# Two-block attention kernel: layer-0 low-part subtraction moved to the Pool engine with its start-up order rearranged, and layer-1 query PSUM copies redistributed between Vector and Scalar

A Trainium2 kernel in raw Bass, reviewed for correctness before it was run.

## The reference

~~~python
import numpy as np
import jax
import jax.numpy as jnp
def _softmax(x, axis=-1):
    return jax.nn.softmax(x, axis=axis)
def _gelu(x):
    return jax.nn.gelu(x, approximate=True)
def _silu(x):
    return jax.nn.silu(x)
def _sigmoid(x):
    return jax.nn.sigmoid(x)
def _layernorm(x, axis=-1, eps=1e-05):
    m = jnp.mean(x, axis=axis, keepdims=True)
    v = jnp.var(x, axis=axis, keepdims=True)
    return (x - m) / jnp.sqrt(v + eps)
def _scatter_add(tgt, idx, src, axis=0):
    return tgt.at[idx].add(src)
def _segment_sum(src, seg, n):
    return jax.ops.segment_sum(src, seg, n)
kernel_name = 'mk_cond_seq_d2_seqx_r8_f9d781'
def setup_inputs(seed: int=0):
    np.random.seed(seed)
    _w = jnp.asarray
    def _rec_inputs():
        import jax
        import jax.numpy as jnp
        _rk = jax.random.key(seed)
        x = -0.0003929 + 0.9999 * jax.random.normal(jax.random.fold_in(_rk, 1), (4, 256, 256), jnp.float32)
        _lenS = 256 - jax.random.randint(jax.random.fold_in(_rk, 7), (4,), 0, max(1, 256 // 4) + 1, jnp.int32)
        _lenS2 = 256 - jax.random.randint(jax.random.fold_in(_rk, 8), (4,), 0, max(1, 256 // 4) + 1, jnp.int32)
        pos_BxS = jnp.broadcast_to(jnp.arange(256, dtype=jnp.int32), (4, 256))
        cond_2048 = 0.00782532 + 1.00527 * jax.random.normal(jax.random.fold_in(_rk, 12), (4, 256), jnp.float32)
        return (x, pos_BxS, cond_2048)
    x, pos_BxS, cond_2048 = _rec_inputs()
    def _L0_cond_setup():
        import jax, jax.numpy as jnp
        import numpy as np
        HIDDEN, NQ, NKV, HD, INTER = (256, 8, 1, 32, 1024)
        B, S = (4, 256)
        EPS = 1e-06
        ROPE_BASE = 10000.0
        def ada_rms(x, t, w, tw):
            n = x * jax.lax.rsqrt(jnp.mean(jnp.square(x), axis=-1, keepdims=True) + EPS)
            scale = t @ tw.T
            return n * (w * (1.0 + scale))[:, None, :]
        def apply_rope(x, pos_ids):
            half = HD // 2
            inv_freq = 1.0 / ROPE_BASE ** (jnp.arange(0, HD, 2, dtype=jnp.float32) / HD)
            ang = pos_ids.astype(jnp.float32)[:, :, None] * inv_freq
            cos = jnp.concatenate([jnp.cos(ang), jnp.cos(ang)], axis=-1)[:, None]
            sin = jnp.concatenate([jnp.sin(ang), jnp.sin(ang)], axis=-1)[:, None]
            x1, x2 = (x[..., :half], x[..., half:])
            rot = jnp.concatenate([-x2, x1], axis=-1)
            return x * cos + rot * sin
        key = jax.random.key(seed)
        ks = jax.random.split(key, 12)
        f32 = jnp.float32
        inp = {'x': jax.random.normal(ks[0], (B, S, HIDDEN), f32), 'pos_ids': jnp.broadcast_to(jnp.arange(S, dtype=jnp.int32), (B, S)), 'time_emb': jax.random.normal(ks[1], (B, HIDDEN), f32), 'ln1_w': jnp.ones((HIDDEN,), f32), 'ln1_tw': jax.random.normal(ks[2], (HIDDEN, HIDDEN), f32) * 0.02, 'ln2_w': jnp.ones((HIDDEN,), f32), 'ln2_tw': jax.random.normal(ks[3], (HIDDEN, HIDDEN), f32) * 0.02, 'Wq': jax.random.normal(ks[4], (NQ * HD, HIDDEN), f32) * 0.02, 'Wk': jax.random.normal(ks[5], (NKV * HD, HIDDEN), f32) * 0.02, 'Wv': jax.random.normal(ks[6], (NKV * HD, HIDDEN), f32) * 0.02, 'Wo': jax.random.normal(ks[7], (HIDDEN, NQ * HD), f32) * 0.02, 'Wg': jax.random.normal(ks[8], (INTER, HIDDEN), f32) * 0.02, 'Wu': jax.random.normal(ks[9], (INTER, HIDDEN), f32) * 0.02, 'Wd': jax.random.normal(ks[10], (HIDDEN, INTER), f32) * 0.02}
        return inp
    _L0_cond_all = _L0_cond_setup()
    _L0_cond_in = {k: v for k, v in _L0_cond_all.items() if k in ('ln1_w', 'ln1_tw', 'ln2_w', 'ln2_tw', 'Wq', 'Wk', 'Wv', 'Wo', 'Wg', 'Wu', 'Wd')}
    del _L0_cond_all
    def _L1_cond_setup():
        import jax, jax.numpy as jnp
        import numpy as np
        D_MODEL = 256
        N_HEADS = 16
        N_KV_HEADS = 4
        HEAD_DIM = D_MODEL // N_HEADS
        N_GROUPS = N_HEADS // N_KV_HEADS
        BLOCK_SIZE = 128
        WINDOW = 32
        GLOBAL_EVERY = 64
        LATENT = 64
        ROPE_THETA = 10000.0
        LN_EPS = 1e-05
        def _rope_tables(T, dtype):
            freqs = 1.0 / ROPE_THETA ** (jnp.arange(0, HEAD_DIM, 2, dtype=jnp.float32) / HEAD_DIM)
            emb = jnp.arange(T, dtype=jnp.float32)[:, None] * freqs[None, :]
            cos = jnp.concatenate([jnp.cos(emb), jnp.cos(emb)], axis=-1).astype(dtype)
            sin = jnp.concatenate([jnp.sin(emb), jnp.sin(emb)], axis=-1).astype(dtype)
            return (cos, sin)
        def _rotate_half(x):
            h = x.shape[-1] // 2
            return jnp.concatenate([-x[..., h:], x[..., :h]], axis=-1)
        def _sparse_mask(T):
            idx = jnp.arange(T)
            blk = idx // BLOCK_SIZE
            future_block = blk[None, :] > blk[:, None]
            outside_window = jnp.abs(idx[None, :] - idx[:, None]) > WINDOW
            global_visible = jnp.broadcast_to((idx % GLOBAL_EVERY == 0)[None, :], (T, T))
            return outside_window & ~global_visible | future_block
        key = jax.random.key(seed)
        ks = jax.random.split(key, 9)
        B, T = (2, 256)
        s = 0.02
        return {'x': jax.random.normal(ks[0], (B, T, D_MODEL), jnp.float32), 't_emb': jax.random.normal(ks[1], (B, D_MODEL), jnp.float32), 'W_ada': jax.random.normal(ks[2], (2 * D_MODEL, D_MODEL), jnp.float32) * s, 'b_ada': jnp.zeros((2 * D_MODEL,), jnp.float32), 'Wq': jax.random.normal(ks[3], (N_HEADS * HEAD_DIM, D_MODEL), jnp.float32) * s, 'Wkd': jax.random.normal(ks[4], (LATENT, D_MODEL), jnp.float32) * s, 'Wku': jax.random.normal(ks[5], (N_KV_HEADS * HEAD_DIM, LATENT), jnp.float32) * s, 'Wvu': jax.random.normal(ks[6], (N_KV_HEADS * HEAD_DIM, LATENT), jnp.float32) * s, 'Wo': jax.random.normal(ks[7], (D_MODEL, N_HEADS * HEAD_DIM), jnp.float32) * s}
    _L1_cond_all = _L1_cond_setup()
    _L1_cond_in = {k: v for k, v in _L1_cond_all.items() if k in ('W_ada', 'b_ada', 'Wq', 'Wkd', 'Wku', 'Wvu', 'Wo')}
    del _L1_cond_all
    return {'x': x, 'pos_BxS': pos_BxS, 'cond_2048': cond_2048, 'L0_cond_ln1_w': _L0_cond_in['ln1_w'], 'L0_cond_ln1_tw': _L0_cond_in['ln1_tw'], 'L0_cond_ln2_w': _L0_cond_in['ln2_w'], 'L0_cond_ln2_tw': _L0_cond_in['ln2_tw'], 'L0_cond_Wq': _L0_cond_in['Wq'], 'L0_cond_Wk': _L0_cond_in['Wk'], 'L0_cond_Wv': _L0_cond_in['Wv'], 'L0_cond_Wo': _L0_cond_in['Wo'], 'L0_cond_Wg': _L0_cond_in['Wg'], 'L0_cond_Wu': _L0_cond_in['Wu'], 'L0_cond_Wd': _L0_cond_in['Wd'], 'L1_cond_W_ada': _L1_cond_in['W_ada'], 'L1_cond_b_ada': _L1_cond_in['b_ada'], 'L1_cond_Wq': _L1_cond_in['Wq'], 'L1_cond_Wkd': _L1_cond_in['Wkd'], 'L1_cond_Wku': _L1_cond_in['Wku'], 'L1_cond_Wvu': _L1_cond_in['Wvu'], 'L1_cond_Wo': _L1_cond_in['Wo']}
def reference(x, pos_BxS, cond_2048, L0_cond_ln1_w, L0_cond_ln1_tw, L0_cond_ln2_w, L0_cond_ln2_tw, L0_cond_Wq, L0_cond_Wk, L0_cond_Wv, L0_cond_Wo, L0_cond_Wg, L0_cond_Wu, L0_cond_Wd, L1_cond_W_ada, L1_cond_b_ada, L1_cond_Wq, L1_cond_Wkd, L1_cond_Wku, L1_cond_Wvu, L1_cond_Wo):
    import jax
    import jax.numpy as jnp
    def _L0_cond_ref(x, pos_ids, time_emb, ln1_w, ln1_tw, ln2_w, ln2_tw, Wq, Wk, Wv, Wo, Wg, Wu, Wd):
        import jax, jax.numpy as jnp
        import numpy as np
        HIDDEN, NQ, NKV, HD, INTER = (256, 8, 1, 32, 1024)
        B, S = (4, 256)
        EPS = 1e-06
        ROPE_BASE = 10000.0
        def ada_rms(x, t, w, tw):
            n = x * jax.lax.rsqrt(jnp.mean(jnp.square(x), axis=-1, keepdims=True) + EPS)
            scale = t @ tw.T
            return n * (w * (1.0 + scale))[:, None, :]
        def apply_rope(x, pos_ids):
            half = HD // 2
            inv_freq = 1.0 / ROPE_BASE ** (jnp.arange(0, HD, 2, dtype=jnp.float32) / HD)
            ang = pos_ids.astype(jnp.float32)[:, :, None] * inv_freq
            cos = jnp.concatenate([jnp.cos(ang), jnp.cos(ang)], axis=-1)[:, None]
            sin = jnp.concatenate([jnp.sin(ang), jnp.sin(ang)], axis=-1)[:, None]
            x1, x2 = (x[..., :half], x[..., half:])
            rot = jnp.concatenate([-x2, x1], axis=-1)
            return x * cos + rot * sin
        b, s, _ = x.shape
        g = NQ // NKV
        res = x
        h = ada_rms(x, time_emb, ln1_w, ln1_tw)
        q = (h @ Wq.T).reshape(b, s, NQ, HD).transpose(0, 2, 1, 3)
        k = (h @ Wk.T).reshape(b, s, NKV, HD).transpose(0, 2, 1, 3)
        v = (h @ Wv.T).reshape(b, s, NKV, HD).transpose(0, 2, 1, 3)
        q = apply_rope(q, pos_ids)
        k = apply_rope(k, pos_ids)
        qg = q.reshape(b, NKV, g, s, HD)
        scores = jnp.einsum('bkgsd,bktd->bkgst', qg, k) / jnp.sqrt(jnp.float32(HD))
        attn = jax.nn.softmax(scores, axis=-1)
        ctx = jnp.einsum('bkgst,bktd->bkgsd', attn, v)
        ctx = ctx.reshape(b, NQ, s, HD).transpose(0, 2, 1, 3).reshape(b, s, NQ * HD)
        x = res + ctx @ Wo.T
        res = x
        h = ada_rms(x, time_emb, ln2_w, ln2_tw)
        mlp = jax.nn.silu(h @ Wg.T) * (h @ Wu.T) @ Wd.T
        return res + mlp
    def _L1_cond_ref(x, t_emb, W_ada, b_ada, Wq, Wkd, Wku, Wvu, Wo):
        import jax, jax.numpy as jnp
        import numpy as np
        D_MODEL = 256
        N_HEADS = 16
        N_KV_HEADS = 4
        HEAD_DIM = D_MODEL // N_HEADS
        N_GROUPS = N_HEADS // N_KV_HEADS
        BLOCK_SIZE = 128
        WINDOW = 32
        GLOBAL_EVERY = 64
        LATENT = 64
        ROPE_THETA = 10000.0
        LN_EPS = 1e-05
        def _rope_tables(T, dtype):
            freqs = 1.0 / ROPE_THETA ** (jnp.arange(0, HEAD_DIM, 2, dtype=jnp.float32) / HEAD_DIM)
            emb = jnp.arange(T, dtype=jnp.float32)[:, None] * freqs[None, :]
            cos = jnp.concatenate([jnp.cos(emb), jnp.cos(emb)], axis=-1).astype(dtype)
            sin = jnp.concatenate([jnp.sin(emb), jnp.sin(emb)], axis=-1).astype(dtype)
            return (cos, sin)
        def _rotate_half(x):
            h = x.shape[-1] // 2
            return jnp.concatenate([-x[..., h:], x[..., :h]], axis=-1)
        def _sparse_mask(T):
            idx = jnp.arange(T)
            blk = idx // BLOCK_SIZE
            future_block = blk[None, :] > blk[:, None]
            outside_window = jnp.abs(idx[None, :] - idx[:, None]) > WINDOW
            global_visible = jnp.broadcast_to((idx % GLOBAL_EVERY == 0)[None, :], (T, T))
            return outside_window & ~global_visible | future_block
        B, T, C = x.shape
        proj = t_emb @ W_ada.T + b_ada
        scale, shift = (proj[:, :C], proj[:, C:])
        mu = jnp.mean(x, axis=-1, keepdims=True)
        var = jnp.mean(jnp.square(x - mu), axis=-1, keepdims=True)
        h = (x - mu) * jax.lax.rsqrt(var + LN_EPS)
        h = h * (1.0 + scale[:, None, :]) + shift[:, None, :]
        q = (h @ Wq.T).reshape(B, T, N_HEADS, HEAD_DIM).transpose(0, 2, 1, 3)
        c_kv = h @ Wkd.T
        k = (c_kv @ Wku.T).reshape(B, T, N_KV_HEADS, HEAD_DIM).transpose(0, 2, 1, 3)
        v = (c_kv @ Wvu.T).reshape(B, T, N_KV_HEADS, HEAD_DIM).transpose(0, 2, 1, 3)
        cos, sin = _rope_tables(T, x.dtype)
        cos, sin = (cos[None, None], sin[None, None])
        q = q * cos + _rotate_half(q) * sin
        k = k * cos + _rotate_half(k) * sin
        k_exp = jnp.repeat(k, N_GROUPS, axis=1)
        v_exp = jnp.repeat(v, N_GROUPS, axis=1)
        mask = _sparse_mask(T)
        scores = jnp.einsum('bhtd,bhsd->bhts', q, k_exp) / jnp.sqrt(jnp.asarray(HEAD_DIM, x.dtype))
        scores = jnp.where(mask[None, None], jnp.asarray(-jnp.inf, x.dtype), scores)
        attn = jax.nn.softmax(scores, axis=-1)
        y = jnp.einsum('bhts,bhsd->bhtd', attn, v_exp)
        out = y.transpose(0, 2, 1, 3).reshape(B, T, C) @ Wo.T
        return x + out
    x = _L0_cond_ref(x, pos_BxS, cond_2048, L0_cond_ln1_w, L0_cond_ln1_tw, L0_cond_ln2_w, L0_cond_ln2_tw, L0_cond_Wq, L0_cond_Wk, L0_cond_Wv, L0_cond_Wo, L0_cond_Wg, L0_cond_Wu, L0_cond_Wd)
    x = _L1_cond_ref(x, cond_2048, L1_cond_W_ada, L1_cond_b_ada, L1_cond_Wq, L1_cond_Wkd, L1_cond_Wku, L1_cond_Wvu, L1_cond_Wo)
    return x
_drawn_inputs = setup_inputs
def setup_inputs(seed=0):
    import zlib
    import numpy as np
    out = dict(_drawn_inputs(seed))
    spreads = {'L0_cond_ln1_w': (1.0, 0.6), 'L0_cond_ln2_w': (1.0, 0.6), 'L1_cond_b_ada': (0.0, 0.8)}
    factors = {'cond_2048': 3.047,
     'L0_cond_ln1_tw': 8.0,
     'L0_cond_ln2_tw': 3.263,
     'L0_cond_Wq': 8.0,
     'L0_cond_Wk': 8.0,
     'L0_cond_Wv': 7.672,
     'L0_cond_Wo': 8.0,
     'L1_cond_W_ada': 8.0,
     'L1_cond_Wq': 8.0,
     'L1_cond_Wkd': 8.0,
     'L1_cond_Wku': 8.0,
     'L1_cond_Wvu': 8.0,
     'L1_cond_Wo': 8.0}
    for name, (base, spread) in spreads.items():
        noise = np.random.default_rng([zlib.crc32(name.encode()), seed]).standard_normal(out[name].shape)
        drawn = base * np.exp(spread * noise) if base else spread * noise
        out[name] = jnp.asarray(drawn.astype(out[name].dtype))
    for name, factor in factors.items():
        out[name] = (out[name] * factor).astype(out[name].dtype)
    return out
~~~

## The kernel before

This version passed the check below.

Parts that the change does not touch are left out, as marked.

~~~python
from contextlib import ExitStack
import numpy as np
import concourse.bass as bass
from concourse import mybir
ALU = mybir.AluOpType
ACT = mybir.ActivationFunctionType
AX_X = mybir.AxisListType.X
F32 = mybir.dt.float32
F32R = mybir.dt.float32r
BF16 = mybir.dt.bfloat16
I32 = mybir.dt.int32
P = 128
B, S, C = 4, 256, 256
RING = 8
NT = B * S // P
HALVES = S // P
CF = C // P
H0, D0 = 8, 32
QK0 = (H0 + 1) * D0
INTER = 1024
NI = INTER // P
EPS0 = 1e-6
H1, D1, G1 = 16, 16, 4
LATENT = 64
KV1 = G1 * D1
EPS1 = 1e-5
BLOCK, WINDOW, GLOBAL_EVERY = 128, 32, 64
MASKED = -1e30
QUERIES = [(0, 128), (128, 176), (176, 256)]
KEYS = [
# ... lines 31 to 35 left out
KCOL = [0, 128, 128 + 37]
WIDE = 162
TWO_PI = 2.0 * np.pi
ROUND = 1.5 * 2.0 ** 23
# ... lines 40 to 42 left out
PI_SAFE = 3.1415925
# ... lines 44 to 75 left out
def build_two_blocks(nc, d, out):
    with ExitStack() as ctx:
        def sb(name, shape, dt=F32):
            return ctx.enter_context(nc.sbuf_tensor(name, shape, dt))
        def sem(name):
            return ctx.enter_context(nc.semaphore(name))
        bank = [ctx.enter_context(nc.psum_tensor(f"bank{i}", [P, 512], F32)) for i in range(8)]
# ... lines 83 to 166 left out
        v1 = [[v1_rooms[3 * b + c][0][:, v1_rooms[3 * b + c][1] * V1W:(v1_rooms[3 * b + c][1] + 1) * V1W] for c in range(3)] for b in range(B)]
        qT1 = qT[:, :, :, :]
        ld_cond = sem("ld_cond"); ld_x = [sem(f"ld_x{i}") for i in range(2)]; ld_xt = [sem(f"ld_xt{b}") for b in range(B)]; ld_tab = sem("ld_tab")
        ld_qkv = sem("ld_qkv"); ld_wo0 = sem("ld_wo0"); ld_mlp = [sem(f"ld_mlp{i}") for i in range(2)]
        ld_cond2 = sem("ld_cond2"); ld_l1 = sem("ld_l1"); ld_id = sem("ld_id"); stored = sem("stored")
        const_ready = sem("const_ready")
        split_w = sem("split_w")
        cond1_done = sem("cond1_done"); cond2_done = sem("cond2_done")
        s_ready = sem("s_ready")
        sumsq_done = sem("sumsq_done"); meansq_done = sem("meansq_done"); rstd_done = sem("rstd_done")
        prep = sem("prep")
        trig_done = sem("trig_done"); table_ready = sem("table_ready")
        hT_ready = sem("hT_ready"); qkv_done = sem("qkv_done"); v0_done = sem("v0_done")
        rope_mul = sem("rope_mul"); rope_add = sem("rope_add"); hi_done = sem("hi_done"); lo_done = sem("lo_done")
        qk_turned = sem("qk_turned"); qT_act = sem("qT_act"); qT_dve = sem("qT_dve"); kT_done = sem("kT_done")
        s_done = sem("s_done"); max_done = sem("max_done"); max_hi = sem("max_hi"); max_split = sem("max_split")
        mt_done = sem("mt_done"); mt_copied = sem("mt_copied"); m_rows = [sem(f"m_rows{i}") for i in range(2)]
        st_done = sem("st_done"); exp_done = sem("exp_done"); pv_done = sem("pv_done")
        recip_done = sem("recip_done"); ctx_done = sem("ctx_done"); ct_done = sem("ct_done"); ctxT_done = sem("ctxT_done")
        wo_done = sem("wo_done"); x1_done = sem("x1_done")
        xn_done = sem("xn_done"); xnT_done = sem("xnT_done"); hhi_done = sem("hhi_done"); hlo_done = sem("hlo_done")
        gate_done = sem("gate_done"); up_done = sem("up_done"); silu_done = sem("silu_done"); prod_done = sem("prod_done")
        acthi_done = sem("acthi_done"); actlo_done = sem("actlo_done"); down_done = sem("down_done"); x2_done = sem("x2_done")
        bn_done = sem("bn_done"); mv_done = sem("mv_done"); ln_done = sem("ln_done"); lnT_done = sem("lnT_done"); h1_done = sem("h1_done")
        c_done = sem("c_done"); cT_done = sem("cT_done"); kv_done = sem("kv_done"); v1_done = sem("v1_done"); kmul_done = sem("kmul_done")
        kadd_done = sem("kadd_done"); khi_done = sem("khi_done"); klo_done = sem("klo_done"); k1_turned = sem("k1_turned"); kT1_act = sem("kT1_act"); kT1_dve = sem("kT1_dve")
        q1_done = sem("q1_done"); q1mul = sem("q1mul"); q1add = sem("q1add"); q1hi = sem("q1hi"); q1lo = sem("q1lo")
        q1_turned = sem("q1_turned"); qT1_act = sem("qT1_act"); qT1_dve = sem("qT1_dve")
        k_ones = sem("k_ones"); v1_filled = sem("v1_filled"); sums_copied = sem("sums_copied"); tok_done = sem("tok_done")
        S_UNITS = [8, 12]
        ST_UNITS = 8
        def s_unit(layer, b, u):
            return (0 if layer == 0 else B * S_UNITS[0]) + b * S_UNITS[layer] + u
        def st_unit(layer, b, i):
            return layer * B * ST_UNITS + b * ST_UNITS + i
        def turn(layer, b):
            return layer * B + b
        def kT1_copied(n):
            b, c = divmod(n, 3)
            return (kT1_act, b + 1) if c == 1 else (kT1_dve, 2 * b + 1 + c // 2)
        def rows_moved(n):
            return 16 * (n // 2 + 1) if n < B else 16 * (B // 2 + 2 * ((n - B) // 2 + 1))
        BANK_S, BANK_ST, BANK_PV, BANK_CT, BANK_MISC = (0, 1), (2, 3), (4, 5), 6, 7
        SLOTS = B * ST_UNITS
        PV_LAG = 2
        AT_TURN_MAX, AT_COPY_MAX = 4 - ST_UNITS, 5 - ST_UNITS
        AT_SUMS, AT_TOK, AT_NORM = (7, 11), (8, 12), (9, 13)
        AT_TURN, AT_CTXT, AT_OUT, AT_RESIDUAL, AT_SQUARES, AT_SECOND = 14, 15, 16, 17, 18, 19
        AT_COND2, AT_VECTORS = 21, 22
        AT_SCALE_XN, AT_TURN_XN, AT_H_HI, AT_H_LO = (23, 23, 28, 28), (24, 25, 29, 30), (25, 26, 30, 31), (26, 27, 31, 32)
        def ready(slot, slots):
            return [t for t, at in enumerate(slots) if at == slot]
        def due(slot, offset):
            b, rest = divmod(slot - offset, ST_UNITS)
            return [b] if rest == 0 and 0 <= b < B else []
        EARLY = ({5: 2, 6: 3, 7: 3}, {2: 2, 3: 2, 4: 3, 5: 3, 6: 2})
        FIRST = (1, 2)
        def early_units(layer, t):
            first = sum(n for at, n in EARLY[layer].items() if at < t)
            return range(first, first + EARLY[layer].get(t, 0))
        def score_units(layer, slot):
            per = S_UNITS[layer]
            upto = lambda n: min(B * per, (n + 13) * per // ST_UNITS, per + FIRST[layer] + 2 * (n + 1))
            return [divmod(g, per) for g in range(upto(slot - 1) if slot >= 0 else per, upto(slot))]
        BANK_XN = (0, 1, 0, 1, 6, 7, 6, 7)
        BANK_Q1 = (0, 7, 6, 7, 6, 7, 6, 6)
        block = ctx.enter_context(nc.Block())
        @block.sync
        def _(sp):
            def load(dst, name, done, pat=None, **kw):
                src = d[name]
                sp.dma_start(dst, src.rearrange(pat, **kw) if pat else src).then_inc(done, 16)
            load(cond_t[:], "cond_t", ld_cond, "(f p) b -> p f b", p=P)
            load(ln_w[:], "ln_w", ld_cond)
            load(tw1, "tw1", ld_cond, "(f p) o -> p f o", p=P)
            for b in range(B):
                sp.dma_start(hT[:, :, b * S:(b + 1) * S], d["x_t"].rearrange("(f p) t -> p f t", p=P)[:, :, b * S:(b + 1) * S]).then_inc(ld_xt[b], 16)
                if b == 0:
# ... lines 245 to 255 left out
            for layer in range(2):
                for b in range(B):
                    sp.wait_ge(mt_copied, turn(layer, b) + 1)
                    rows = max_rows[:, turn(layer, b) % 2, :].bitcast(F32)
                    if layer == 0:
                        sp.dma_start(qT[3 * D0:3 * D0 + 2, b, :, :].bitcast(F32), rows[0:2 * H0, :]).then_inc(m_rows[b % 2], 16)
                        continue
                    for par in range(2):
                        at = 64 * par + 3 * D1
                        sp.dma_start(qT1[at:at + 2, b, :, :].bitcast(F32),
                                     rows[H1 * par:H1 * par + H1, :]).then_inc(m_rows[b % 2], 16)
            for b in range(B):
                sp.wait_ge(x1_done, turn(1, b) + 1)
                sp.dma_start(out.rearrange("b (h p) f -> b p h f", p=P)[b], x[:, 2 * b:2 * b + 2, :]).then_inc(stored, 16)
            sp.wait_ge(stored, 16 * B)
        @block.gpsimd
        def _(pool):
            pool.memset(minus_half[:], -0.5).then_inc(const_ready, 1)
            pool.memset(v0[:, :, D0:2 * D0], 1.0).then_inc(const_ready, 1)
            pool.wait_ge(ld_id, 48)
            pool.tensor_scalar(ident_r[:], ident[:], 1.0, 1.0, ALU.mult, ALU.mult).then_inc(const_ready, 1)
            for i in range(2):
                pool.tensor_scalar(k_parts[:, i, 3 * D0:4 * D0].rearrange("p (a c) -> p a c", a=2),
                                   ones2[:, :].unsqueeze(1).broadcast_to([P, 2, D1]), 1.0, 1.0,
                                   ALU.mult, ALU.mult).then_inc(k_ones, 1)
            pool.wait_ge(const_ready, 2)
            for i in range(2):
                pool.wait_ge(meansq_done, i + 1)
                pool.tensor_tensor(rstd[:, 0, 4 * i:4 * i + 4], meansq[:, 0, 4 * i:4 * i + 4], minus_half[:, 0:4], ALU.pow).then_inc(rstd_done, 1)
            pool.tensor_scalar(ident_b[:], ident[:], 1.0, 1.0, ALU.mult, ALU.mult).then_inc(const_ready, 1)
            pool.tensor_scalar(mask_b[:], mask_f, 1.0, 1.0, ALU.mult, ALU.mult).then_inc(const_ready, 1)
            for t in range(NT):
                n = t % 2
                pool.wait_ge(rope_mul, t + 1)
                if t >= 2:
                    pool.wait_ge(lo_done, t - 1)
                    pool.wait_ge(hi_done, t - 1)
                pool.tensor_tensor(roped[:, n, :], rope_c[:, n, :], rope_s[:, n, :], ALU.add).then_inc(rope_add, 1)
            chunks = [(d[("w_g", "w_u")[g]][f * P:(f + 1) * P, :], w_gu_hi[:, g, f, :], w_gu_lo[:, g, f, :])
                      for g in range(2) for f in range(CF)]
            chunks += [(d["w_d"][n * 512:(n + 1) * 512, :].rearrange("(j p) o -> p j o", p=P),
                        w_d_hi[:, 4 * n:4 * n + 4, :], w_d_lo[:, 4 * n:4 * n + 4, :]) for n in range(2)]
            def load_chunk(n):
                dst = stage[:, n % 2, :] if n < 2 * CF else stage[:, n % 2, :].rearrange("p (j o) -> p j o", o=C)
                pool.dma_start(dst, chunks[n][0]).then_inc(ld_mlp[n % 2], 16)
            def split_chunk(n):
                _, hi, lo = chunks[n]
                src = stage[:, n % 2, :] if n < 2 * CF else stage[:, n % 2, :].rearrange("p (j o) -> p j o", o=C)
                pool.wait_ge(ld_mlp[n % 2], 16 * (n // 2 + 1))
                pool.tensor_scalar(hi, src, 1.0, 1.0, ALU.mult, ALU.mult).then_inc(split_w, 1)
                pool.wait_ge(split_w, 2 * n + 1)
                pool.tensor_tensor(lo, src, hi, ALU.subtract).then_inc(split_w, 1)
                if n + 2 < len(chunks):
                    pool.wait_ge(split_w, 2 * n + 2)
# ... lines 310 to 314 left out
            for b in range(B):
                pool.wait_ge(meansq_done, 3 + b)
                pool.tensor_tensor(rstd[:, 1, 2 * b:2 * b + 2], meansq[:, 1, 2 * b:2 * b + 2], minus_half[:, 0:2], ALU.pow).then_inc(rstd_done, 1)
            def rstd1(t):
                pool.wait_ge(meansq_done, 3 + B + t)
                pool.tensor_tensor(rstd[:, 2, t:t + 1], meansq[:, 2, t:t + 1], minus_half[:, 0:1], ALU.pow).then_inc(rstd_done, 1)
            def around_v1(tiles):
                for tile in tiles:
# ... lines 323 to 326 left out
            def q1_sum(t):
                n = t % 2
                pool.wait_ge(q1mul, t + 1)
                if t >= 2:
                    pool.wait_ge(q1lo, t - 1)
                pool.tensor_tensor(roped[:, n, 0:C], rope_c[:, n, 0:C], rope_s[:, n, 0:C], ALU.add).then_inc(q1add, 1)
            def q1_lo(t):
                n = t % 2
                pool.wait_ge(q1hi, t + 1)
                q = q1_parts[:, n]
                pool.tensor_tensor(q[:, :, 1, :], roped[:, n, 0:C].rearrange("p (h c) -> p h c", h=H1), q[:, :, 0, :], ALU.subtract).then_inc(q1lo, 1)
            v1_tiles = [tile for of_batch in v1 for tile in of_batch]
            around_v1(v1_tiles[9:])
# ... lines 340 to 359 left out
        def _(pe):
# ... lines 361 to 367 left out
            def project0(t):
# ... lines 369 to 373 left out
                for k in range(CF):
                    last = mm(bank[n][:, 0:QK0 + D0], hT[:, k, t * P:(t + 1) * P], w_qkv[:, k, :], k == 0, k == CF - 1)
                last.then_inc(qkv_done, 1)
            def turn0(t):
                n = t % 2
                pe.wait_ge(lo_done, t + 1)
                if t == 0:
                    pe.wait_ge(const_ready, 3)
                    pe.wait_ge(k_ones, 2)
                if t >= 2:
                    pe.wait_ge(qT_act, t - 1)
                    pe.wait_ge(qT_dve, t - 1)
                for h in range(H0):
                    parts = q0_parts[:, n, h].rearrange("p a c -> p (a c)")
                    last = mm(bank[2 + 2 * n + h // 4][0:3 * D0, (h % 4) * P:(h % 4 + 1) * P], parts, ident_r[:])
                    if h == 3:
                        last.then_inc(qk_turned, 1)
                last.then_inc(qk_turned, 1)
                if t:
                    pe.wait_ge(kT_done, t)
                mm(bank[6][:, 0:P], k_parts[:, n, :], ident_r[:]).then_inc(qk_turned, 1)
            def scores(layer, b, u):
                unit = s_unit(layer, b, u)
                o = bank[BANK_S[unit % 2]]
                if u == 0 and layer == 0:
                    pe.wait_ge(qT_act, 2 * b + 2)
                    pe.wait_ge(qT_dve, 2 * b + 2)
                    pe.wait_ge(kT_done, 2 * b + 2)
                    if b == 0:
                        pe.wait_ge(rope_mul, NT)
                        pe.wait_ge(v0_done, NT)
                if u == 0 and layer == 1:
                    pe.wait_ge(qT1_act, 2 * b + 2)
                    pe.wait_ge(qT1_dve, 2 * b + 2)
                    pe.wait_ge(kT1_act, b + 1)
                    pe.wait_ge(kT1_dve, 2 * b + 2)
                    if b == 0:
                        pe.wait_ge(const_ready, 5)
                        pe.wait_ge(q1mul, 1)
                        pe.wait_ge(v1_done, B)
                        pe.wait_ge(kmul_done, B)
                if unit >= 2 and not (layer == 1 and b == 0 and u < 2):
                    pe.wait_ge(max_done, unit - 1)
                if layer == 0:
                    half, pair = divmod(u, 4)
                    for j in range(2):
                        last = mm(o[:, j * S:(j + 1) * S], qT[0:3 * D0, b, 2 * pair + j, half * P:(half + 1) * P],
                                  kT[0:3 * D0, b * S:(b + 1) * S])
                else:
# ... lines 423 to 427 left out
                    og = o[:].rearrange("p (j c) -> p j c", j=count)[:, :, 0:width]
                    mm(og, ident_b[:], mask_b[:, mc:mc + width].unsqueeze(1).broadcast_to([P, count, width]), True, False)
                    for j in range(count):
                        last = mm(og[:, j, :], qT1[r, b, pair0 + j, q0:q0 + P], kT1[b][r, (pair0 + j) // 2, kc:kc + width], False, True)
                last.then_inc(s_done, 1)
            def turn_max(layer, b):
# ... lines 434 to 442 left out
                    if n - 2 > 0:
                        pe.wait_ge(x1_done, layer * B + max(0, b - 2))
                for half in range(HALVES):
                    m = 2 * (H0, H1)[layer]
                    last = mm(bank[BANK_MISC][0:m, half * P:(half + 1) * P], max_parts[:, n % 2, half, 0:m], ident_r[:])
                last.then_inc(mt_done, 1)
            def scores_t(layer, b, i):
                unit = st_unit(layer, b, i)
                o = bank[BANK_ST[unit % 2]]
                if i == 0:
                    pe.wait_ge(m_rows[b % 2], rows_moved(turn(layer, b)))
                    if b == 0:
                        pe.wait_ge((qT_act, qT1_act)[layer], NT)
                        pe.wait_ge((qT_dve, qT1_dve)[layer], NT)
                        if layer == 0:
                            pe.wait_ge(kT_done, NT)
                        else:
                            pe.wait_ge(kT1_act, B)
                            pe.wait_ge(kT1_dve, 2 * B)
                if unit >= 2 and not (layer == 1 and b == 0 and i < 2):
                    pe.wait_ge(exp_done, unit - 1)
                side, second, slot = i // 4, i // 2 % 2, i % 2
                if layer == 0:
                    pair, kh = 2 * side + slot, second
                    last = mm(o[:], kT[0:3 * D0 + 2, b * S + kh * P:b * S + (kh + 1) * P],
                              qT[0:3 * D0 + 2, b, 2 * pair:2 * pair + 2, :])
                else:
                    g, par = 2 * side + slot, second
                    r = slice(64 * par, 64 * par + 3 * D1 + 2)
                    og = o[:].rearrange("p (j q) -> p j q", j=2)
                    mm(og, ident_b[:], mask_b[:, P + WIDE:].unsqueeze(1).broadcast_to([P, 2, S]), True, False)
                    for (q0, q1), kc in zip(QUERIES, KCOL):
                        last = mm(og[:, :, q0:q1], kT1[b][r, g, kc:kc + P], qT1[r, b, 2 * g:2 * g + 2, q0:q1], False, True)
                last.then_inc(st_done, 1)
            def pv(layer, b, i):
# ... lines 478 to 487 left out
                if layer == 0:
                    mm(o, v0[:, 2 * b + second, :], p.rearrange("p k s q -> p s k q"), second == 0, second == 1).then_inc(pv_done, 1)
                    return
                g = 2 * side + slot
                for c, (q0, q1) in enumerate(QUERIES):
# ... lines 493 to 675 left out
                    pe.wait_ge(cT_done, 20)
                if t >= 3:
                    pe.wait_ge(q1mul, t - 1 if t < NT - 1 else t)
                for k in range(CF):
                    last = mm(bank[BANK_Q1[t]][:, 0:C], hT[:, k, t * P:(t + 1) * P], w_q1[:, k, :], k == 0, k == 1)
                last.then_inc(q1_done, 1)
            def turn_q1(t):
                pe.wait_ge(q1lo, t + 1)
                if t == 0:
                    pe.wait_ge(x2_done, NT)
                for hb in range(2):
                    if t:
                        pe.wait_ge((qT1_act, qT1_dve)[hb], t)
                    for j in range(4):
                        pair = 4 * hb + j
                        parts = q1_parts[:, t % 2, 2 * pair:2 * pair + 2].rearrange("p h a c -> p (h a c)")
                        last = mm(bank[4 + hb][:, j * P:(j + 1) * P], parts, ident_r[:])
                    last.then_inc(q1_turned, 1)
            for j in range(NI):
                gate_up(1, j)
                if j % 2 == 1:
                    down(j // 2)
                if j in (5, 7):
                    turn_ln((j - 5) // 2)
            down(4)
# ... lines 701 to 740 left out
        def _(act):
            act.dma_start(pos_i[:], d["pos"]).then_inc(ld_tab, 16)
            act.dma_start(inv_freq[:], d["c_inv_freq"]).then_inc(ld_tab, 16)
            for i in range(2):
                act.dma_start(x[:, 4 * i:4 * i + 4, :], d["x"].rearrange("b (h p) f -> p (b h) f", p=P)[:, 4 * i:4 * i + 4, :]).then_inc(ld_x[i], 16)
            act.dma_start(ident[:], d["c_ident"]).then_inc(ld_id, 16)
            act.dma_start(ones2[:], d["c_ones"]).then_inc(ld_id, 16)
            act.dma_start(mask_f, d["c_mask"]).then_inc(ld_id, 16)
            for t in range(NT):
                if t % 4 == 0:
# ... lines 751 to 757 left out
            def hi0(t):
# ... lines 759 to 764 left out
                act.activation(k_parts[:, n, 0:2 * D0].rearrange("p (a c) -> p a c", a=2),
                               roped[:, n, H0 * D0:QK0].unsqueeze(1).broadcast_to([P, 2, D0]), ACT.Copy).then_inc(hi_done, 1)
            def value0(t):
                act.wait_ge(rope_mul, t + 1)
                if t % 4 == 0:
                    act.wait_ge(rstd_done, 1 + t // 4)
                act.activation(v0[:, t, 0:D0], bank[t % 2][:, QK0:QK0 + D0], ACT.Copy, scale=rstd[:, 0, t:t + 1]).then_inc(v0_done, 1)
            def qT0(t):
                act.wait_ge(qk_turned, 3 * t + 1)
                act.activation(qT[0:3 * D0, t // 2, 0:4, (t % 2) * P:(t % 2 + 1) * P],
                               bank[2 + 2 * (t % 2)][0:3 * D0, :].rearrange("p (h c) -> p h c", h=4), ACT.Copy).then_inc(qT_act, 1)
                act.wait_ge(qk_turned, 3 * t + 3)
                act.activation(kT[:, t * P:(t + 1) * P], bank[6][:, 0:P], ACT.Copy).then_inc(kT_done, 1)
            value0(0)
            for t in range(NT):
# ... lines 780 to 785 left out
            def exp(layer, b, i):
                unit = st_unit(layer, b, i)
                act.wait_ge(st_done, unit + 1)
                if unit == 0:
                    act.wait_ge(const_ready, 5)
                if unit >= RING:
                    act.wait_ge(pv_done, unit - RING + 1)
                act.activation(probs[:, unit % RING, :], bank[BANK_ST[unit % 2]][:], ACT.Exp,
                               scale=float((D0, D1)[layer]) ** -0.5).then_inc(exp_done, 1)
            def copy_sums(layer, b, side):
                n = 2 * turn(layer, b) + side
                act.wait_ge(pv_done, st_unit(layer, b, 4 * side + 3) + 1)
                if n >= 2:
                    act.wait_ge(tok_done, n - 1)
                act.activation(sums_v[:, side, :], bank[BANK_PV[side]][:], ACT.Copy).then_inc(sums_copied, 1)
            def copy_ctxT(layer, b):
                n = turn(layer, b)
                act.wait_ge(ct_done, n + 1)
                if n:
                    act.wait_ge(wo_done, n)
                act.activation(ctxT[:].rearrange("p k q -> p (k q)"), bank[BANK_CT][:], ACT.Copy).then_inc(ctxT_done, 1)
            def sumsq1(b):
                act.wait_ge(x1_done, b + 1)
# ... lines 809 to 825 left out
            def act_hi_part(c, j):
                n = c * NI + j
                act.wait_ge(prod_done, n + 1)
                act.activation(act_hi[:, j, c * 512:(c + 1) * 512], prod[:, n % 2, :], ACT.Copy).then_inc(acthi_done, 1)
            def attention(layer):
                for slot in range(SLOTS + (AT_SUMS[1], AT_CTXT)[layer] - ST_UNITS + 1):
# ... lines 832 to 870 left out
            def latent_copies(c):
# ... lines 872 to 874 left out
                for (tile, at, keys) in ((0, 0, slice(0, 128)), (1, 0, slice(0, 65, 64)), (1, 2, slice(96, 222)),
                                         (2, 0, slice(131, 256)), (2, 125, slice(0, 129, 64))):
                    width = len(range(keys.start, keys.stop, keys.step or 1))
                    act.activation(dst[:, :, tile, at:at + width], src[:, :, keys], ACT.Copy).then_inc(cT_done, 2)
            def values1(b):
                act.wait_ge(kv_done, b + 1)
                if b == 0:
                    act.wait_ge(actlo_done, 2 * NI)
                for c in range(3):
                    last = act.activation(v1[b][c][:, 0:4 * G1 * D1].rearrange("p (g a e) -> p g a e", g=G1, a=4)[:, :, 1, :], bank[1][:, c * P + KV1:(c + 1) * P].rearrange("p (g e) -> p g e", g=G1), ACT.Copy)
                last.then_inc(v1_done, 1)
            def k1_hi(b):
# ... lines 887 to 889 left out
                src = roped_k.rearrange("p c (g e) -> p (c g) e", g=G1).unsqueeze(2).broadcast_to([P, 3 * G1, 2, D1])
                act.activation(k1_parts[b % 2][:, :, :, 0:D1], src, ACT.Copy)
                act.activation(k1_parts[b % 2][:, :, :, D1:2 * D1], src, ACT.Copy).then_inc(khi_done, 1)
            def q1_hi(t):
                n = t % 2
                act.wait_ge(q1add, t + 1)
                if t >= 2:
                    act.wait_ge(q1_turned, 2 * (t - 1))
                elif t == 0:
                    act.wait_ge(up_done, 2 * NI)
                act.activation(q1_parts[:, n, :, 0:3:2, :], roped[:, n, 0:C].rearrange("p (h c) -> p h c", h=H1)
                               .unsqueeze(2).broadcast_to([P, H1, 2, D1]), ACT.Copy).then_inc(q1hi, 1)
            def qT1_copy(t):
                act.wait_ge(q1_turned, 2 * t + 1)
                act.activation(qT1[:, t // 2, 0:4, (t % 2) * P:(t % 2 + 1) * P],
                               bank[4][:].rearrange("p (h c) -> p h c", h=4), ACT.Copy).then_inc(qT1_act, 1)
            def kT1_copy(b):
                act.wait_ge(k1_turned, 3 * b + 2)
                act.activation(kT1[b][:, :, KCOL[1]:KCOL[1] + P], bank[2 + (3 * b + 1) % 2][:].rearrange("p (g k) -> p g k", g=G1),
                               ACT.Copy).then_inc(kT1_act, 1)
            for t in range(4):
                h1_part(t)
            latent_copies(0)
            h1_part(4)
            values1(0)
            k1_hi(0)
            values1(1)
            h1_part(5)
# ... lines 918 to 938 left out
        def _(dve):
# ... lines 940 to 968 left out
            def mean_square(i):
                dve.wait_ge(sumsq_done, 4 * i + 4)
                dve.tensor_scalar(meansq[:, 0, 4 * i:4 * i + 4], sumsq[:, 0, 4 * i:4 * i + 4], 1.0 / C, EPS0, ALU.mult, ALU.add).then_inc(meansq_done, 1)
            def tables(i):
                ts = slice(4 * i, 4 * i + 4)
                dve.wait_ge(rstd_done, 1 + i)
                dve.wait_ge(trig_done, 1)
                r = rstd[:, 0, ts].unsqueeze(2).broadcast_to([P, 4, D0 // 2])
                dve.tensor_tensor(cos0[:, ts], trig[:, 1, ts], r, ALU.mult).then_inc(table_ready, 1)
                dve.tensor_tensor(sin0[:, ts, 1, :], trig[:, 0, ts], r, ALU.mult).then_inc(table_ready, 1)
# ... lines 979 to 983 left out
            def rope0(t):
                n = t % 2
                dve.wait_ge(qkv_done, t + 1)
                if t % 4 == 0:
                    dve.wait_ge(table_ready, 3 * (t // 4 + 1))
                if t >= 2:
                    dve.wait_ge(rope_add, t - 1)
                heads = bank[n][:, 0:QK0].rearrange("p (m c) -> p m c", c=D0 // 2)
                halves = bank[n][:, 0:QK0].rearrange("p (m a c) -> p m a c", a=2, c=D0 // 2)
                dve.tensor_tensor(rope_c[:, n, :].rearrange("p (m c) -> p m c", c=D0 // 2), heads,
                                  cos0[:, t, :].unsqueeze(1).broadcast_to([P, 2 * (H0 + 1), D0 // 2]), ALU.mult)
                dve.tensor_tensor(rope_s[:, n, :].rearrange("p (m a c) -> p m a c", a=2, c=D0 // 2), halves[:, :, ::-1, :],
                                  sin0[:, t, :, :].unsqueeze(1).broadcast_to([P, H0 + 1, 2, D0 // 2]), ALU.mult).then_inc(rope_mul, 1)
            def lo0(t):
                n = t % 2
                dve.wait_ge(hi_done, t + 1)
                q = q0_parts[:, n]
                dve.tensor_tensor(q[:, :, 1, :], roped[:, n, 0:H0 * D0].rearrange("p (h c) -> p h c", h=H0), q[:, :, 0, :], ALU.subtract)
                dve.tensor_tensor(k_parts[:, n, 2 * D0:3 * D0], roped[:, n, H0 * D0:QK0], k_parts[:, n, 0:D0], ALU.subtract).then_inc(lo_done, 1)
            def qkT0(t):
                dve.wait_ge(qk_turned, 3 * t + 2)
                dve.tensor_copy(qT[0:3 * D0, t // 2, 4:8, (t % 2) * P:(t % 2 + 1) * P],
                                bank[3 + 2 * (t % 2)][0:3 * D0, :].rearrange("p (h c) -> p h c", h=4)).then_inc(qT_dve, 1)
            def row_max(layer, b, u):
                unit = s_unit(layer, b, u)
                n = turn(layer, b)
                dve.wait_ge(s_done, unit + 1)
                o = bank[BANK_S[unit % 2]]
                if u == 0 and n >= 2:
                    dve.wait_ge(max_split, n - 1)
                if layer == 0:
                    half, pair = divmod(u, 4)
                    dst, src = neg_max[:, n % 2, half * H0 + 2 * pair:half * H0 + 2 * pair + 2], o[:].rearrange("p (j c) -> p j c", j=2)
                else:
                    pairs = neg_max[:, n % 2, :].rearrange("p (a n r) -> p a n r", a=HALVES, r=2)[:, :, :, u % 2]
# ... lines 1019 to 1024 left out
            def split_max(layer, b):
                n = turn(layer, b)
                h = (H0, H1)[layer]
                dve.wait_ge(max_done, s_unit(layer, b, S_UNITS[layer] - 1) + 1)
                if n >= 2:
# ... lines 1030 to 1037 left out
                dve.wait_ge(max_hi, n + 1)
                dve.tensor_tensor(lo, src, hi, ALU.subtract).then_inc(max_split, 1)
            def copy_max(layer, b):
                n = turn(layer, b)
# ... lines 1042 to 1077 left out
            def scale_xn(t):
                dve.wait_ge(rstd_done, 2 + t // 2 + 1)
                if t >= 2:
                    dve.wait_ge(xnT_done, t - 1)
                dve.tensor_scalar(xn[:, t % 2, :], x[:, t, :], rstd[:, 1, t:t + 1], None, ALU.mult).then_inc(xn_done, 1)
            def h_lo_part(t):
                dve.wait_ge(hhi_done, t + 1)
# ... lines 1085 to 1097 left out
            def act_lo_part(c, j):
                n = c * NI + j
                dve.wait_ge(acthi_done, n + 1)
                sl = slice(c * 512, (c + 1) * 512)
                dve.tensor_tensor(act_lo[:, j, sl], prod[:, n % 2, :], act_hi[:, j, sl], ALU.subtract).then_inc(actlo_done, 1)
            def residual2(t):
                dve.wait_ge(down_done, t + 1)
# ... lines 1105 to 1127 left out
                        for t in ready(slot, AT_H_LO):
                            h_lo_part(t)
            def second_norm(b):
                dve.wait_ge(sumsq_done, NT + 2 * b + 2)
                dve.tensor_scalar(meansq[:, 1, 2 * b:2 * b + 2], sumsq[:, 1, 2 * b:2 * b + 2], 1.0 / C, EPS0, ALU.mult, ALU.add).then_inc(meansq_done, 1)
            rope0(0)
            mean_square(1)
            scale_x(2)
            rope0(1)
            scale_x(3)
            tables(1)
            for t in range(NT):
                lo0(t)
                if t >= 1:
                    qkT0(t - 1)
                if t + 2 < NT:
                    rope0(t + 2)
                for u in early_units(0, t):
                    row_max(0, 0, u)
            split_max(0, 0)
            qkT0(NT - 1)
            copy_max(0, 0)
            attention(0)
            product(0, 0)
            normalise(0, B - 1, 1)
# ... lines 1153 to 1176 left out
            def layer_norm(t):
# ... lines 1178 to 1181 left out
                dve.wait_ge(mv_done, t + 1)
                dve.tensor_scalar(meansq[:, 2, t:t + 1], mean_var[:, t, 1:2], EPS1, None, ALU.add).then_inc(meansq_done, 1)
            def scale_ln(t):
                dve.wait_ge(rstd_done, 2 + B + t + 1)
                if t >= 2:
                    dve.wait_ge(lnT_done, t - 1)
                else:
                    dve.wait_ge(xnT_done, NT)
                dve.tensor_scalar(xn[:, t % 2, :], x[:, t, :], mean_var[:, t, 0:1], rstd[:, 2, t:t + 1], ALU.subtract, ALU.mult).then_inc(ln_done, 1)
            for j in range(NI):
                product(1, j)
# ... lines 1193 to 1217 left out
            def k1_lo(b):
                dve.wait_ge(khi_done, b + 1)
                src = roped_k.rearrange("p c (g e) -> p (c g) e", g=G1).unsqueeze(2).broadcast_to([P, 3 * G1, 2, D1])
                dst = k1_parts[b % 2]
                dve.tensor_tensor(dst[:, :, :, 2 * D1:3 * D1], src, dst[:, :, :, 0:D1], ALU.subtract).then_inc(klo_done, 1)
            def kT1_copy(b, c):
                dve.wait_ge(k1_turned, 3 * b + c + 1)
# ... lines 1225 to 1227 left out
            def rope_q(t):
                n = t % 2
                dve.wait_ge(q1_done, t + 1)
                if t >= 2:
                    dve.wait_ge(q1add, t - 1)
                q = bank[BANK_Q1[t]][:, 0:C]
                dve.tensor_tensor(rope_c[:, n, 0:C].rearrange("p (m c) -> p m c", c=D1 // 2), q.rearrange("p (m c) -> p m c", c=D1 // 2),
                                  rope_q1[:, n, 0:1, :].broadcast_to([P, 2 * H1, D1 // 2]), ALU.mult)
                dve.tensor_tensor(rope_s[:, n, 0:C].rearrange("p (m a c) -> p m a c", a=2, c=D1 // 2),
                                  q.rearrange("p (m a c) -> p m a c", a=2, c=D1 // 2)[:, :, ::-1, :],
                                  rope_q1[:, n, 1:3, :].unsqueeze(1).broadcast_to([P, H1, 2, D1 // 2]), ALU.mult).then_inc(q1mul, 1)
            def qT1_copy(t):
                dve.wait_ge(q1_turned, 2 * t + 2)
                dve.tensor_copy(qT1[:, t // 2, 4:8, (t % 2) * P:(t % 2 + 1) * P],
                                bank[5][:].rearrange("p (h c) -> p h c", h=4)).then_inc(qT1_dve, 1)
            residual2(3)
            layer_norm(3)
            scale_ln(2)
            scale_ln(3)
            residual2(4)
            layer_norm(4)
            residual2(5)
            layer_norm(5)
            scale_ln(4)
            residual2(6)
            layer_norm(6)
            scale_ln(5)
# ... lines 1255 to 1290 left out
TRIG_BEFORE = 4
PREP_ARG = 11
def kernel(**inputs):
# ... lines 1294 to 1317 left out
    for name, v in laid.items():
        v = _np.ascontiguousarray(v)
        arrays[f"in_{name}_dram"] = v
        dram[name] = nc.dram_tensor(f"in_{name}_dram", v.shape, _mybir.dt.from_np(v.dtype), kind="ExternalInput").ap()
    out = nc.dram_tensor("out_0_dram", (B, S, C), _mybir.dt.float32, kind="ExternalOutput").ap()
# ... lines 1323 to 1326 left out
~~~

## The change

The change takes load off the Vector engine in the two projection phases. In layer 0 the low parts of the roped queries and keys are now computed on Pool, one tile behind the rope sum. Pool also computes the first `rstd` group before it waits for the identity, and builds `ident_b` and `mask_b` after the loop. In layer 1 Vector copies the second half of the turned queries only for the first `VECTOR_COPIES` tiles and Scalar copies it for the rest, so the semaphores are renamed for the half they count.

~~~diff
--- before.py
+++ after.py
@@ -190,9 +190,9 @@
         bn_done = sem("bn_done"); mv_done = sem("mv_done"); ln_done = sem("ln_done"); lnT_done = sem("lnT_done"); h1_done = sem("h1_done")
         c_done = sem("c_done"); cT_done = sem("cT_done"); kv_done = sem("kv_done"); v1_done = sem("v1_done"); kmul_done = sem("kmul_done")
         kadd_done = sem("kadd_done"); khi_done = sem("khi_done"); klo_done = sem("klo_done"); k1_turned = sem("k1_turned"); kT1_act = sem("kT1_act"); kT1_dve = sem("kT1_dve")
         q1_done = sem("q1_done"); q1mul = sem("q1mul"); q1add = sem("q1add"); q1hi = sem("q1hi"); q1lo = sem("q1lo")
-        q1_turned = sem("q1_turned"); qT1_act = sem("qT1_act"); qT1_dve = sem("qT1_dve")
+        q1_turned = sem("q1_turned"); qT1_first = sem("qT1_first"); qT1_second = sem("qT1_second")
         k_ones = sem("k_ones"); v1_filled = sem("v1_filled"); sums_copied = sem("sums_copied"); tok_done = sem("tok_done")
         S_UNITS = [8, 12]
         ST_UNITS = 8
         def s_unit(layer, b, u):
@@ -228,8 +228,9 @@
             per = S_UNITS[layer]
             upto = lambda n: min(B * per, (n + 13) * per // ST_UNITS, per + FIRST[layer] + 2 * (n + 1))
             return [divmod(g, per) for g in range(upto(slot - 1) if slot >= 0 else per, upto(slot))]
         BANK_XN = (0, 1, 0, 1, 6, 7, 6, 7)
+        VECTOR_COPIES = 2
         BANK_Q1 = (0, 7, 6, 7, 6, 7, 6, 6)
         block = ctx.enter_context(nc.Block())
         @block.sync
         def _(sp):
@@ -271,27 +272,41 @@
         @block.gpsimd
         def _(pool):
             pool.memset(minus_half[:], -0.5).then_inc(const_ready, 1)
             pool.memset(v0[:, :, D0:2 * D0], 1.0).then_inc(const_ready, 1)
+            def rstd0(i):
+                pool.wait_ge(meansq_done, i + 1)
+                pool.tensor_tensor(rstd[:, 0, 4 * i:4 * i + 4], meansq[:, 0, 4 * i:4 * i + 4], minus_half[:, 0:4], ALU.pow).then_inc(rstd_done, 1)
+            pool.wait_ge(const_ready, 2)
+            rstd0(0)
             pool.wait_ge(ld_id, 48)
             pool.tensor_scalar(ident_r[:], ident[:], 1.0, 1.0, ALU.mult, ALU.mult).then_inc(const_ready, 1)
             for i in range(2):
                 pool.tensor_scalar(k_parts[:, i, 3 * D0:4 * D0].rearrange("p (a c) -> p a c", a=2),
                                    ones2[:, :].unsqueeze(1).broadcast_to([P, 2, D1]), 1.0, 1.0,
                                    ALU.mult, ALU.mult).then_inc(k_ones, 1)
-            pool.wait_ge(const_ready, 2)
-            for i in range(2):
-                pool.wait_ge(meansq_done, i + 1)
-                pool.tensor_tensor(rstd[:, 0, 4 * i:4 * i + 4], meansq[:, 0, 4 * i:4 * i + 4], minus_half[:, 0:4], ALU.pow).then_inc(rstd_done, 1)
-            pool.tensor_scalar(ident_b[:], ident[:], 1.0, 1.0, ALU.mult, ALU.mult).then_inc(const_ready, 1)
-            pool.tensor_scalar(mask_b[:], mask_f, 1.0, 1.0, ALU.mult, ALU.mult).then_inc(const_ready, 1)
-            for t in range(NT):
+            def sum0(t):
                 n = t % 2
                 pool.wait_ge(rope_mul, t + 1)
                 if t >= 2:
                     pool.wait_ge(lo_done, t - 1)
                     pool.wait_ge(hi_done, t - 1)
                 pool.tensor_tensor(roped[:, n, :], rope_c[:, n, :], rope_s[:, n, :], ALU.add).then_inc(rope_add, 1)
+            def lo0(t):
+                n = t % 2
+                pool.wait_ge(hi_done, t + 1)
+                q = q0_parts[:, n]
+                pool.tensor_tensor(q[:, :, 1, :], roped[:, n, 0:H0 * D0].rearrange("p (h c) -> p h c", h=H0), q[:, :, 0, :], ALU.subtract)
+                pool.tensor_tensor(k_parts[:, n, 2 * D0:3 * D0], roped[:, n, H0 * D0:QK0], k_parts[:, n, 0:D0], ALU.subtract).then_inc(lo_done, 1)
+            for t in range(NT):
+                if t == 1:
+                    rstd0(1)
+                sum0(t)
+                if t:
+                    lo0(t - 1)
+            lo0(NT - 1)
+            pool.tensor_scalar(ident_b[:], ident[:], 1.0, 1.0, ALU.mult, ALU.mult).then_inc(const_ready, 1)
+            pool.tensor_scalar(mask_b[:], mask_f, 1.0, 1.0, ALU.mult, ALU.mult).then_inc(const_ready, 1)
             chunks = [(d[("w_g", "w_u")[g]][f * P:(f + 1) * P, :], w_gu_hi[:, g, f, :], w_gu_lo[:, g, f, :])
                       for g in range(2) for f in range(CF)]
             chunks += [(d["w_d"][n * 512:(n + 1) * 512, :].rearrange("(j p) o -> p j o", p=P),
                         w_d_hi[:, 4 * n:4 * n + 4, :], w_d_lo[:, 4 * n:4 * n + 4, :]) for n in range(2)]
@@ -402,10 +417,10 @@
                     if b == 0:
                         pe.wait_ge(rope_mul, NT)
                         pe.wait_ge(v0_done, NT)
                 if u == 0 and layer == 1:
-                    pe.wait_ge(qT1_act, 2 * b + 2)
-                    pe.wait_ge(qT1_dve, 2 * b + 2)
+                    pe.wait_ge(qT1_first, 2 * b + 2)
+                    pe.wait_ge(qT1_second, 2 * b + 2)
                     pe.wait_ge(kT1_act, b + 1)
                     pe.wait_ge(kT1_dve, 2 * b + 2)
                     if b == 0:
                         pe.wait_ge(const_ready, 5)
@@ -451,10 +466,10 @@
                 o = bank[BANK_ST[unit % 2]]
                 if i == 0:
                     pe.wait_ge(m_rows[b % 2], rows_moved(turn(layer, b)))
                     if b == 0:
-                        pe.wait_ge((qT_act, qT1_act)[layer], NT)
-                        pe.wait_ge((qT_dve, qT1_dve)[layer], NT)
+                        pe.wait_ge((qT_act, qT1_first)[layer], NT)
+                        pe.wait_ge((qT_dve, qT1_second)[layer], NT)
                         if layer == 0:
                             pe.wait_ge(kT_done, NT)
                         else:
                             pe.wait_ge(kT1_act, B)
@@ -684,9 +699,9 @@
                 if t == 0:
                     pe.wait_ge(x2_done, NT)
                 for hb in range(2):
                     if t:
-                        pe.wait_ge((qT1_act, qT1_dve)[hb], t)
+                        pe.wait_ge((qT1_first, qT1_second)[hb], t)
                     for j in range(4):
                         pair = 4 * hb + j
                         parts = q1_parts[:, t % 2, 2 * pair:2 * pair + 2].rearrange("p h a c -> p (h a c)")
                         last = mm(bank[4 + hb][:, j * P:(j + 1) * P], parts, ident_r[:])
@@ -901,9 +916,13 @@
                                .unsqueeze(2).broadcast_to([P, H1, 2, D1]), ACT.Copy).then_inc(q1hi, 1)
             def qT1_copy(t):
                 act.wait_ge(q1_turned, 2 * t + 1)
                 act.activation(qT1[:, t // 2, 0:4, (t % 2) * P:(t % 2 + 1) * P],
-                               bank[4][:].rearrange("p (h c) -> p h c", h=4), ACT.Copy).then_inc(qT1_act, 1)
+                               bank[4][:].rearrange("p (h c) -> p h c", h=4), ACT.Copy).then_inc(qT1_first, 1)
+                if t >= VECTOR_COPIES:
+                    act.wait_ge(q1_turned, 2 * t + 2)
+                    act.activation(qT1[:, t // 2, 4:8, (t % 2) * P:(t % 2 + 1) * P],
+                                   bank[5][:].rearrange("p (h c) -> p h c", h=4), ACT.Copy).then_inc(qT1_second, 1)
             def kT1_copy(b):
                 act.wait_ge(k1_turned, 3 * b + 2)
                 act.activation(kT1[b][:, :, KCOL[1]:KCOL[1] + P], bank[2 + (3 * b + 1) % 2][:].rearrange("p (g k) -> p g k", g=G1),
                                ACT.Copy).then_inc(kT1_act, 1)
@@ -993,14 +1012,8 @@
                 dve.tensor_tensor(rope_c[:, n, :].rearrange("p (m c) -> p m c", c=D0 // 2), heads,
                                   cos0[:, t, :].unsqueeze(1).broadcast_to([P, 2 * (H0 + 1), D0 // 2]), ALU.mult)
                 dve.tensor_tensor(rope_s[:, n, :].rearrange("p (m a c) -> p m a c", a=2, c=D0 // 2), halves[:, :, ::-1, :],
                                   sin0[:, t, :, :].unsqueeze(1).broadcast_to([P, H0 + 1, 2, D0 // 2]), ALU.mult).then_inc(rope_mul, 1)
-            def lo0(t):
-                n = t % 2
-                dve.wait_ge(hi_done, t + 1)
-                q = q0_parts[:, n]
-                dve.tensor_tensor(q[:, :, 1, :], roped[:, n, 0:H0 * D0].rearrange("p (h c) -> p h c", h=H0), q[:, :, 0, :], ALU.subtract)
-                dve.tensor_tensor(k_parts[:, n, 2 * D0:3 * D0], roped[:, n, H0 * D0:QK0], k_parts[:, n, 0:D0], ALU.subtract).then_inc(lo_done, 1)
             def qkT0(t):
                 dve.wait_ge(qk_turned, 3 * t + 2)
                 dve.tensor_copy(qT[0:3 * D0, t // 2, 4:8, (t % 2) * P:(t % 2 + 1) * P],
                                 bank[3 + 2 * (t % 2)][0:3 * D0, :].rearrange("p (h c) -> p h c", h=4)).then_inc(qT_dve, 1)
@@ -1136,9 +1149,8 @@
             rope0(1)
             scale_x(3)
             tables(1)
             for t in range(NT):
-                lo0(t)
                 if t >= 1:
                     qkT0(t - 1)
                 if t + 2 < NT:
                     rope0(t + 2)
@@ -1236,11 +1248,13 @@
                 dve.tensor_tensor(rope_s[:, n, 0:C].rearrange("p (m a c) -> p m a c", a=2, c=D1 // 2),
                                   q.rearrange("p (m a c) -> p m a c", a=2, c=D1 // 2)[:, :, ::-1, :],
                                   rope_q1[:, n, 1:3, :].unsqueeze(1).broadcast_to([P, H1, 2, D1 // 2]), ALU.mult).then_inc(q1mul, 1)
             def qT1_copy(t):
+                if t >= VECTOR_COPIES:
+                    return
                 dve.wait_ge(q1_turned, 2 * t + 2)
                 dve.tensor_copy(qT1[:, t // 2, 4:8, (t % 2) * P:(t % 2 + 1) * P],
-                                bank[5][:].rearrange("p (h c) -> p h c", h=4)).then_inc(qT1_dve, 1)
+                                bank[5][:].rearrange("p (h c) -> p h c", h=4)).then_inc(qT1_second, 1)
             residual2(3)
             layer_norm(3)
             scale_ln(2)
             scale_ln(3)
~~~

## The check

The check is the build for the chip, then a run in the instruction-level simulator with its race detector on. The run must end, and the outputs must be finite and agree with the reference within bounds. The ways it can end:

A. it passes
B. a data race: two accesses to the same memory (SBUF, PSUM or DRAM) that nothing orders, a PSUM bank conflict among them
C. a semaphore race: a wait that different increments can meet, or an increment or clear that is not ordered with a wait and can change what the wait sees
D. deadlock or hang: instructions wait on each other for ever, whether the build finds the cycle, the simulator stops, or the run times out
E. NaN or inf turns up in an output or on the way
F. wrong values: finite, but they differ from the reference by more than the check allows
G. a read of memory that was never written or still holds another tile's data, or an access out of bounds
H. the build refuses the kernel: no space, an operand or instruction that the hardware rules do not allow, or a check of the builder such as low-precision accumulation
I. the chip stops the program with an error

## The review, before the run

**`lo0` on Pool, order.** Pool now runs sum0(0), rstd0(1), sum0(1), lo0(0), sum0(2), lo0(1), …, sum0(7), lo0(6), lo0(7).
- sum0(t) waits `lo_done >= t-1`. That is met by lo0(t-2), which Pool issues just before it.
- lo0(t-1) now sits behind sum0(t), which needs rope0(t). Vector issues rope0(t) in trip t-2, ahead of qkT0(t-1). The old Vector lo0(t-1) also came after rope0(t), so PE needs no new lookahead.
- rstd0(1) waits `meansq_done >= 2` behind sum0(0). sum0(0) needs only rope0(0), which precedes `mean_square(1)` on Vector. `tables(1)` comes after both. There is no cycle.

**`lo0`, data.**
- `roped[n]` is written by sum0(t) and read by lo0(t). The path is `rope_add`, hi0 on Scalar, then `pool.wait_ge(hi_done, t + 1)`, so the Pool-to-Pool read passes through a semaphore.
- Rewriting `roped[n]` waits for both `lo_done` and `hi_done`.
- `q0_parts` and `k_parts` are read by turn0(t-2) before lo0(t) writes them. That holds if hi0(t) follows `qk_turned`, as its own writes into these buffers already require. lo0 inherits it through `hi_done`.
- The first subtraction has no increment; the second carries `lo_done`. Pool instructions run in order on each core, so completion of the second covers the first.
- Vector no longer waits on `hi_done`. Its later qkT0 waits on `qk_turned`, which PE raises only after `lo_done`, so the order survives.
- Dtypes and operand form match `q1_lo`, which already runs on Pool.

**`const_ready`.** The increments still come in the order `minus_half`, `v0`, `ident_r`, `ident_b`, `mask_b`.
- turn0 waits for 3, and `k_ones` still precedes the loop.
- `ident_b` and `mask_b` now come after lo0(7), so `rope_add` no longer implies them. Visible readers are guarded: exp unit 0 waits for 5, as does PE at the first layer-1 scores.
- If `mask_f` shares room with `probs`, the exp wait protects it. Nothing in lo0(0..7) depends on exp.
- `ident_r` now follows rstd0(0). That needs only Scalar squares and Vector's first mean square, and the first visible use of `ident_r` is turn0(0).

**`qT1_second`, two producers.** Vector makes increments 1 and 2 (t = 0, 1); Scalar makes 3 to 8.
- turn_q1(2) waits `qT1_second >= 2` before it fills bank 5. Scalar's copy for t = 2 waits `q1_turned >= 6`, raised after that fill. Both Vector increments therefore precede Scalar's first, and no wait can be met by the wrong one.
- Totals are 8 and 8. scores waits for 2b+2 and scores_t for NT=8.

**Banks 4 and 5.** Each refill of bank 5 waits for the previous copy, whichever engine made it. scores_t(1,0,0) waits for all eight copies before layer-1 PV takes banks 4 and 5.

**`m_rows` DMA into `qT1`.** It follows `mt_copied`, hence turn_max, hence scores(1,b), which waits for both halves of batch b. The DMA cannot be overwritten by a late copy.

**Scalar blocking.** Scalar's copy for t = 2 now also needs Vector's copy of t = 1. A cycle would need Vector to reach that copy only after a Scalar instruction that follows qT1_copy(2). Neither engine's layer-1 loop is shown in full. rope_q and the scores waits put no such dependence there. For t >= 3 Scalar waits only on PE and its own earlier copies.

**Names.** Every visible use of `qT1_act` and `qT1_dve` is renamed.

**Numerics.** The arithmetic is the same; only the engines differ.

**Least trusted place.** The later `ident_b`/`mask_b` deserve the least trust, since an unseen user of `ident_b` or of `mask_f`'s memory might have relied on `rope_add`. The hidden layer-1 order on Scalar and Vector comes next.

Chances: A 85%, B 6%, C 2%, D 4%, E 0.5%, F 1%, G 0.5%, H 1%, I 0%.

Forecast: A

## The result

The version passed the check.

## Why

The check passed. No earlier try or run with a part left out is shown, so the account below rests on the printed code, and each slip named is not run.

**Pool's own order in layer 0.** `sum0(t)` rewrites `roped[:, n, :]`, which `lo0(t-2)` reads. Its guard is `pool.wait_ge(lo_done, t - 1)`. The calls run `sum0(t-1)`, `lo0(t-2)`, `sum0(t)`, so exactly t-1 increments of `lo_done` stand in front of that wait. With `lo0` two tiles behind instead of one, `lo0(t-2)` would stand after `sum0(t)` and Pool would wait on itself.

**`rstd0(1)` at `t == 1`.** Vector's order is `rope0(0)`, `mean_square(1)`, `rope0(1)`, `tables(1)`, and then `rope0(2)` in trip 0. `tables(1)` waits `dve.wait_ge(rstd_done, 1 + i)`, that is 2. `sum0(2)` needs `rope0(2)`, so `rstd0(1)` must stand in front of `sum0(2)`, and it does. With `if t == 3`, Pool would sit in `sum0(2)` ahead of `rstd0(1)` while Vector sat in `tables(1)` ahead of `rope0(2)`: a deadlock.

**Data into `lo0`.** Pool reads `q0_parts` and `k_parts` high parts after `pool.wait_ge(hi_done, t + 1)`. Its two writes end in one increment of `lo_done`, on the second subtraction, and `turn0` waits `pe.wait_ge(lo_done, t + 1)`. Vector lost its direct tie to these buffers. It keeps one through `dve.wait_ge(qk_turned, 3 * t + 2)`, since PE raises that count after `lo_done`.

**`const_ready`.** The order of its five increments is unchanged, so 3 still means `ident_r` and 5 still means `mask_b`. `ident_b` and `mask_b` now come after `lo0(NT - 1)`. Their visible users are PE's layer-1 `scores` and `scores_t`, covered by the PE wait for 5 at the first layer-1 scores; `act.wait_ge(const_ready, 5)` at the first exp also keeps Scalar's writes to `probs` behind both. Moving one of the two ahead of `ident_r` would let `turn0` meet its count of 3 without `ident_r`; its waits on `lo_done` and `k_ones`, raised later in Pool's queue, would then have to cover it.

**`qT1_second`, two producers.** Vector increments it for t = 0 and 1, Scalar for t = 2 to 7, eight in all. Scalar's first copy waits `act.wait_ge(q1_turned, 2 * t + 2)`, that is 6. PE raises the sixth only after `turn_q1(2)` has waited for `qT1_second` at 2. So both of Vector's increments precede Scalar's first, and each count names one copy. Without Vector's early `return`, there would be 14 increments; PE could then refill bank 5 while the other engine still read it.

**Banks 4 and 5.** Scalar may read bank 5 while PE refills bank 4 for the next tile. These are different banks, and each refill waits on its own half's count. Layer-1 `scores_t` waits for `NT` on both counts before any layer-1 PV can write these banks.

**Row-maximum DMA into `qT1`.** The copies write all partitions, those of the DMA included. The DMA follows `mt_copied`, which follows the scores of batch b, which waited for `2 * b + 2` on both counts.

**Not settled.** The start of `hi0`, the PE loop of layer 0, the rest of the layer-1 call orders on Scalar and Vector, and which tiles share memory lie in lines left out. The pass says that they fit; it does not show by which line. Whether the change saves time is not shown.

## On a chip

A chip run would still have to confirm that the completion of `lo0`'s second Pool subtraction covers the first, which carries no increment: the Trainium skill (GPSIMD Engine Reference) says an instruction completes when all eight cores have drained their writes, and that consecutive Pool instructions are no barrier between cores. The code keeps clear of the cross-core case, because `lo0` reads the same partitions that `sum0` wrote and waits on `hi_done` in between. Nothing shown measures the chip's values or timing for this version.

## The review in hindsight

The forecast was right. Two steps decided it. One was the count on `qT1_second`: "Both Vector increments therefore precede Scalar's first, and no wait can be met by the wrong one." The other was that `sum0(t)`'s wait is "met by lo0(t-2), which Pool issues just before it."

The argument for `rstd0(1)` was enough for the place where it stands: neither `sum0(0)` nor `mean_square(1)` depends on it, and "`tables(1)` comes after both. There is no cycle." It does not mention that `rope0(2)` stands behind `tables(1)`. That link limits how late `rstd0(1)` may go: behind `sum0(2)` it would hang.

The two places given least trust, a later `ident_b`/`mask_b` and the layer-1 order on Scalar and Vector, depend on lines left out. Keeping some chance for B and D there was fair.

## What to carry to other kernels

When a step moves to another engine, write out both engines' new call orders and check that no wait's increment stands behind that wait, directly or through another engine, with the trip numbers filled in. When one engine takes over from another in incrementing one semaphore and waits take partial counts of it, show that the first engine's last increment must precede the second's first; here the wait for the next PSUM fill did that. Where instructions are moved later in a queue, list who relied on them through a later semaphore of the same engine as well as through their own count.
